# A change to a kernel

A Trainium2 kernel in raw Bass. Each change is traced through the code before it is run; then its result is given, and at the end why.

## The inputs

From the reference program:

~~~python
kernel_name = 'mk_gnn_ffn_d4_gnn_r16_d9afd5'
~~~

The reference program's inputs, by name, type and shape:

~~~text
x: float32 [625, 512]
src: int32 [20000]
dst: int32 [20000]
edge_type_32: int32 [20000]
edge_weight: float32 [20000]
edge_weight1: float32 [20000, 1]
L0_gnn_weight: float32 [8, 512, 512]
L0_gnn_bias: float32 [512]
L0_ffn_Wg: float32 [512, 16]
L0_ffn_bg: float32 [16]
L0_ffn_We: float32 [16, 512, 512]
L0_ffn_be: float32 [16, 512]
L1_gnn_W_conv: float32 [512, 128]
L1_gnn_b_conv: float32 [128]
L1_gnn_W_lin: float32 [128, 512]
L1_gnn_b_lin: float32 [512]
L1_ffn_gate_weight: float32 [1, 512, 8]
L1_ffn_experts: float32 [8, 512, 512]
L2_gnn_bases: float32 [8, 512, 512]
L2_gnn_w_comp: float32 [32, 8]
L2_gnn_h_bias: float32 [512]
L2_ffn_W_ih: float32 [4, 2048, 512]
L2_ffn_W_hh: float32 [4, 2048, 512]
L2_ffn_b_ih: float32 [4, 2048]
L2_ffn_b_hh: float32 [4, 2048]
L2_ffn_W_sel: float32 [4, 1536]
L2_ffn_b_sel: float32 [4]
L3_gnn_W1: float32 [512, 1024]
L3_gnn_att_src1: float32 [4, 256]
L3_gnn_att_dst1: float32 [4, 256]
L3_gnn_b1: float32 [1024]
L3_gnn_W2: float32 [1024, 1024]
L3_gnn_att_src2: float32 [4, 256]
L3_gnn_att_dst2: float32 [4, 256]
L3_gnn_b2: float32 [1024]
L3_gnn_fcW: float32 [1024, 512]
L3_gnn_fcb: float32 [512]
L3_ffn_r_w1: float32 [512, 128]
L3_ffn_r_b1: float32 [128]
L3_ffn_r_w2: float32 [128, 3]
L3_ffn_r_b2: float32 [3]
L3_ffn_wq0: float32 [512, 512]
L3_ffn_wk0: float32 [512, 512]
L3_ffn_wv0: float32 [512, 512]
L3_ffn_wo0: float32 [512, 512]
L3_ffn_wq1: float32 [512, 512]
L3_ffn_wk1: float32 [512, 256]
L3_ffn_wv1: float32 [512, 256]
L3_ffn_wo1: float32 [512, 512]
L3_ffn_wq2: float32 [512, 512]
L3_ffn_wk2: float32 [512, 64]
L3_ffn_wv2: float32 [512, 64]
L3_ffn_wo2: float32 [512, 512]
~~~

## The kernel

This version passes the check below. Parts that the changes do not touch are left out, as marked.

~~~python
from contextlib import ExitStack
import concourse.bass as bass
from concourse import mybir
from concourse.alu_op_type import AluOpType as ALU
F32 = mybir.dt.float32
F16 = mybir.dt.float16
BF16 = mybir.dt.bfloat16
U32 = mybir.dt.uint32
I32 = mybir.dt.int32
ACT = mybir.ActivationFunctionType
X_AXIS = mybir.AxisListType.X
RMAX = bass.bass_isa.ReduceOp.absmax
N = 625
D = 512
R = 125
NT = N // R
KC = D // 128
# ... lines 18 to 24 left out
def allocate(nc, ctx, I):
    B = Buffers()
    B.I = I
    def sb(name, shape, dt):
        return ctx.enter_context(nc.sbuf_tensor(name, shape, dt))
    def sem(name):
        return ctx.enter_context(nc.semaphore(name))
    B.x = sb("x", [R, NT, D], F32)
    B.xn_full = sb("xn", [128, NT * D], F32)
    B.xn = B.xn_full[0:R, :].rearrange("p (j d) -> p j d", j=NT)
    B.xnT = sb("xnT", [128, KC * N], F32)
    B.ident = sb("ident", [128, 128], F32)
    B.iota_h = sb("iota_h", [R, N], F16)
    B.iota_f = sb("iota_f", [R, N], F32)
    B.ones = sb("ones", [128, 128], F32)
    B.zero = sb("zero", [128, 512], BF16)
    B.srci = sb("srci", [R, ET], I32)
    B.w = sb("w", [R, ET], F32)
    B.srcf = sb("srcf", [R, ET], F32)
    B.dstf = sb("dstf", [R, ET], F32)
    B.cnt = sb("cnt", [R, NT, N], F32)
    B.wdeg = sb("wdeg", [R, NT], F32)
    B.stats = sb("ln_stats_sb", [R, NT, 6], F32)
    B.mv = sb("ln_mv", [R, NT, 2], F32)
    B.var = sb("ln_var_sb", [R, NT], F32)
    B.root = sb("ln_root", [R, NT], F32)
    B.rstd = sb("ln_rstd_sb", [R, NT], F32)
    B.bank = [ctx.enter_context(nc.psum_tensor(f"bank{i}", [128, 512], F32)) for i in range(8)]
    B.ln_stats, B.ln_aggr, B.ln_rstd, B.ln_norm, B.ln_turn, B.ln_xnT, B.ln_var, B.ln_sqrt = [
        sem(n) for n in ("ln_stats", "ln_aggr", "ln_rstd", "ln_norm", "ln_turn", "ln_xnT", "ln_var", "ln_sqrt")]
    B.ln_calls = 0
    return B
def load_constants(nc, B):
    I = B.I
    with ExitStack() as ctx:
        loaded = ctx.enter_context(nc.semaphore("const_loaded"))
        block = ctx.enter_context(nc.Block())
        @block.sync
        def _(sp):
            sp.dma_start(B.x[:], I["x"].rearrange("(j p) d -> p j d", p=R)).then_inc(loaded, 16)
            sp.dma_start(B.ident[:], I["c_ident"]).then_inc(loaded, 16)
            sp.wait_ge(loaded, 32)
        @block.vector
        def _(dve):
            nc.vector.memset(B.ones[:], 1.0)
            nc.vector.memset(B.zero[:], 0.0)
        @block.gpsimd
        def _(pool):
            nc.gpsimd.iota(B.iota_f[:], [[1, N]], base=0, channel_multiplier=0,
                           allow_small_or_imprecise_dtypes=True)
            nc.gpsimd.iota(B.iota_h[:], [[1, N]], base=0, channel_multiplier=0,
                           allow_small_or_imprecise_dtypes=True)
# ... lines 77 to 107 left out
        def _(pe):
            for j in range(NT):
                pe.wait_ge(B.ln_norm, base + j + 1)
                for c in range(KC):
                    t = nc.tensor.transpose(B.bank[j][:, c * R:(c + 1) * R],
                                            B.xn[:, j, c * 128:(c + 1) * 128], B.ident[0:R, 0:R])
                t.then_inc(B.ln_turn, 1)
        @block.scalar
        def _(act):
            act.wait_ge(B.ln_var, call + 1)
            nc.scalar.activation(B.root[:], B.var[:], ACT.Sqrt).then_inc(B.ln_sqrt, 1)
            for j in range(NT):
                act.wait_ge(B.ln_turn, base + j + 1)
                nc.scalar.copy(B.xnT[:].rearrange("p (c n) -> p c n", c=KC)[:, :, j * R:(j + 1) * R],
                               B.bank[j][:, 0:KC * R].rearrange("p (c n) -> p c n", c=KC)).then_inc(B.ln_xnT, 1)
def count_edges(nc, ctx, B):
    I = B.I
    def sb(name, shape, dt):
        return here.enter_context(nc.sbuf_tensor(name, shape, dt))
    def sem(name):
        return nc.alloc_semaphore(name)
    (loaded, cast, wsplit, hot_ready, hot_used, wcols, done) = [
        sem("cnt_" + n) for n in "loaded cast wsplit hot_ready hot_used wcols done".split()]
    evac = sem("cnt_evac")
    S = N + 3
    TAIL = S - 512
    with ExitStack() as here:
# ... lines 135 to 139 left out
        block = here.enter_context(nc.Block())
# ... lines 141 to 143 left out
        def _(sp):
            for dst, name in ((B.srci, "src"), (dsti, "dst"), (B.w, "edge_weight")):
                sp.dma_start(dst[:], I[name].rearrange("(p k) -> p k", p=R)).then_inc(loaded, 16)
        @block.vector
        def _(dve):
# ... lines 149 to 174 left out
            for m in range(NT):
                nc.vector.tensor_copy(B.cnt[:, m, 0:512], B.bank[m][0:R, :]).then_inc(evac, 1)
                nc.vector.tensor_copy(B.cnt[:, m, 512:N], tail(m)[:, 0:N - 512]).then_inc(evac, 1)
                nc.vector.tensor_reduce(B.wdeg[:, m:m + 1], tail(m)[:, N - 512:TAIL], X_AXIS, ALU.add).then_inc(evac, 1)
# ... lines 179 to 195 left out
def chebyshev(nc, ctx, B):
    I = B.I
    K = I["L0_gnn_weight"].shape[0]
    def sb(name, shape, dt):
        return here.enter_context(nc.sbuf_tensor(name, shape, dt))
    def sem(name):
        return nc.alloc_semaphore(name)
    (w_loaded0, w_loaded1, bias_loaded, deg_done, dinv_step, row_done, lap_step, xw_done, prod_done, b_ready,
     half_ready, w_used, fin, root_done, rsqrt_step) = [sem("cheb_" + n) for n in (
         "w_loaded0 w_loaded1 bias_loaded deg_done dinv_step row_done lap_step xw_done prod_done b_ready "
         "half_ready w_used fin root_done rsqrt_step").split()]
    w_loaded = (w_loaded0, w_loaded1)
    xnT = B.xnT[:].rearrange("p (c n) -> p c n", c=KC)
    with ExitStack() as here:
# ... lines 210 to 219 left out
        block = here.enter_context(nc.Block())
        @block.sync
        def _(sp):
            sp.dma_start(bias[:], I["L0_gnn_bias"].rearrange("(a d) -> a d", a=1)).then_inc(bias_loaded, 16)
            for i, k in enumerate(reversed(range(K))):
                if i >= 2:
                    sp.wait_ge(w_used, i - 1)
                sp.dma_start(wk[:, i % 2], I["L0_gnn_weight"][k].rearrange("(c p) n -> p c n", p=128)
                             ).then_inc(w_loaded[i % 2], 16)
# ... lines 229 to 276 left out
        def _(act):
            act.wait_ge(dinv_step, 3)
            nc.scalar.activation(root[:], deg[:], ACT.Sqrt).then_inc(root_done, 1)
        @block.tensor
        def _(pe):
# ... lines 282 to 293 left out
            for i, k in enumerate(reversed(range(K))):
                pe.wait_ge(w_loaded[i % 2], 16 * (i // 2 + 1))
# ... lines 296 to 322 left out
def route_expert(nc, ctx, B):
    I = B.I
    EX = I["L0_ffn_Wg"].shape[1]
    def sb(name, shape, dt):
        return here.enter_context(nc.sbuf_tensor(name, shape, dt))
    def sem(name):
        return nc.alloc_semaphore(name)
    (g_loaded, e_loaded, mean_ready, logit_done, top_step, exp_done, picked, gate_ready, gate_wide, gate_kept,
     prod_done) = [sem("route_" + n) for n in (
         "g_loaded e_loaded mean_ready logit_done top_step exp_done picked gate_ready gate_wide gate_kept "
         "prod_done").split()]
    xnT = B.xnT[:].rearrange("p (c n) -> p c n", c=KC)
    with ExitStack() as here:
# ... lines 336 to 338 left out
        be = sb("route_be", [1, D], F32)
# ... lines 340 to 351 left out
        block = here.enter_context(nc.Block())
        @block.sync
        def _(sp):
            sp.dma_start(wg[:], I["L0_ffn_Wg"].rearrange("(c p) e -> p c e", p=128)).then_inc(g_loaded, 16)
            sp.dma_start(bg[:], I["L0_ffn_bg"].rearrange("(a e) -> a e", a=1)).then_inc(g_loaded, 16)
            sp.wait_ge(picked, 1)
            e = sp.value_load(pick[0:1, 0:1], min_val=0, max_val=EX - 1)
            sp.dma_start(we[:], I["L0_ffn_We"].rearrange("e (c p) n -> p (e c) n", p=128)[:, bass.ds(e * KC, KC), :]
                         ).then_inc(e_loaded, 16)
            sp.dma_start(be[:], I["L0_ffn_be"][bass.ds(e, 1), :]).then_inc(e_loaded, 16)
        @block.vector
        def _(dve):
            nc.vector.tensor_reduce(total[:], xnT, X_AXIS, ALU.add).then_inc(top_step, 1)
# ... lines 365 to 386 left out
        def _(act):
            act.wait_ge(top_step, 4)
            nc.scalar.activation(score[:], logit[:], ACT.Exp, bias=neg_top[:], accum_out=total_e[:]
                                 ).then_inc(exp_done, 1)
        @block.tensor
        def _(pe):
# ... lines 393 to 403 left out
            for m in range(NT):
                o = B.bank[m][0:R, :]
                nc.tensor.matmul(o, B.ones[0:1, 0:R], be[:], start=True, stop=False)
                for c in range(KC):
                    last = nc.tensor.matmul(o, xnT[:, c, m * R:(m + 1) * R], we[:, c, :], start=False,
# ... lines 409 to 413 left out
def gcn(nc, ctx, B):
    I = B.I
    H = I["L1_gnn_W_conv"].shape[1]
    def sb(name, shape, dt):
        return here.enter_context(nc.sbuf_tensor(name, shape, dt))
    def sem(name):
        return nc.alloc_semaphore(name)
    (loaded, deg_step, root_done, rsqrt_step, h_done, h_scaled, h_stored, idx_kept, hot_ready,
     hot_used, agg_done, agg_kept, bias_ready, bias_done, out_done) = [sem("gcn_" + n) for n in (
         "loaded deg_step root_done rsqrt_step h_done h_scaled h_stored idx_kept hot_ready "
         "hot_used agg_done agg_kept bias_ready bias_done out_done").split()]
    gathered = [sem(f"gcn_gathered{i}") for i in range(SLOTS)]
    idx_ready = [sem(f"gcn_idx_ready{i}") for i in range(SLOTS // LOT)]
    h_dram = nc.dram_tensor("gcn_h_rows", (N, H), F32, kind="Internal").ap()
    xnT = B.xnT[:].rearrange("p (c n) -> p c n", c=KC)
    with ExitStack() as here:
        wc = sb("gcn_wc", [128, KC, H], F32)
        wl = sb("gcn_wl", [H, D], F32)
        bc = sb("gcn_bc", [H, 1], F32)
        bl = sb("gcn_bl", [1, D], F32)
# ... lines 434 to 444 left out
        block = here.enter_context(nc.Block())
        @block.sync
        def _(sp):
            sp.dma_start(wc[:], I["L1_gnn_W_conv"].rearrange("(c p) h -> p c h", p=128)).then_inc(loaded, 16)
            sp.dma_start(wl[:], I["L1_gnn_W_lin"]).then_inc(loaded, 16)
            sp.dma_start(bc[:], I["L1_gnn_b_conv"].rearrange("(h a) -> h a", a=1)).then_inc(loaded, 16)
            sp.dma_start(bl[:], I["L1_gnn_b_lin"].rearrange("(a d) -> a d", a=1)).then_inc(loaded, 16)
            sp.wait_ge(h_scaled, NT)
            sp.dma_start(h_dram.rearrange("(j p) h -> p j h", p=R), h[:]).then_inc(h_stored, 16)
        @block.gpsimd
        def _(pool):
            pool.wait_ge(h_stored, 16)
            with pool.Fori(1, ET // SLOTS + 1) as g:
                for i in range(SLOTS):
                    if i % LOT == 0:
                        pool.wait_ge(h_stored, 16)
# ... lines 461 to 466 left out
        def _(dve):
# ... lines 468 to 477 left out
            for m in range(NT):
                dve.wait_ge(h_done, m + 1)
# ... lines 480 to 511 left out
        def _(act):
            act.wait_ge(deg_step, 3)
            nc.scalar.activation(root[:], deg[:], ACT.Sqrt).then_inc(root_done, 1)
        @block.tensor
        def _(pe):
            pe.wait_ge(loaded, 64)
            for m in range(NT):
                for c in range(KC):
                    last = nc.tensor.matmul(B.bank[2 + m][0:R, 0:H], xnT[:, c, m * R:(m + 1) * R], wc[:, c, :],
                                            start=(c == 0), stop=(c == KC - 1))
                last.then_inc(h_done, 1)
# ... lines 523 to 549 left out
def choose_experts(nc, ctx, B):
    I = B.I
# ... lines 552 to 554 left out
    def sb(name, shape, dt):
        return here.enter_context(nc.sbuf_tensor(name, shape, dt))
    def sem(name):
        return nc.alloc_semaphore(name)
    (g_loaded, w_loaded0, w_loaded1, logit_done, step, sum_done, gates_ready, gatesT_done, pick_step, taken_ready,
     taken_done, prod_done, added) = [sem("choose_" + n) for n in (
         "g_loaded w_loaded0 w_loaded1 logit_done step sum_done gates_ready gatesT_done pick_step taken_ready "
         "taken_done prod_done added").split()]
    w_loaded = (w_loaded0, w_loaded1)
    xnT = B.xnT[:].rearrange("p (c n) -> p c n", c=KC)
    with ExitStack() as here:
        wg = sb("choose_wg", [128, KC, EX], F32)
        we = sb("choose_we", [128, 2, KC, D], F32)
# ... lines 568 to 579 left out
        block = here.enter_context(nc.Block())
        def over_n(ap):
            return ap.rearrange("p (a e) -> p a e", a=1).to_broadcast((R, NT, EX))
        def over_e(ap):
            return ap.rearrange("p (j a) -> p j a", a=1).to_broadcast((R, NT, EX))
        @block.sync
        def _(sp):
            sp.dma_start(wg[:], I["L1_ffn_gate_weight"].rearrange("a (c p) e -> p (a c) e", p=128)
                         ).then_inc(g_loaded, 16)
            for e in range(EX):
                if e >= 2:
                    sp.wait_ge(prod_done, NT * (e - 1))
                sp.dma_start(we[:, e % 2], I["L1_ffn_experts"][e].rearrange("(c p) n -> p c n", p=128)
                             ).then_inc(w_loaded[e % 2], 16)
        @block.vector
        def _(dve):
# ... lines 596 to 599 left out
            for it in range(SINKHORN_ITERS):
                dve.wait_ge(sum_done, it + 1)
                nc.vector.tensor_reduce(by_e[:], B.bank[6][0:R, 0:NT * EX].rearrange("p (j e) -> p e j", j=NT),
                                        X_AXIS, ALU.add).then_inc(step, 1)
# ... lines 604 to 608 left out
                nc.vector.tensor_reduce(by_n[:], gates[:], X_AXIS, ALU.add).then_inc(step, 1)
# ... lines 610 to 632 left out
            nc.vector.tensor_reduce(last_e[:], order[:], X_AXIS, ALU.max).then_inc(pick_step, 1)
# ... lines 634 to 650 left out
        def _(pe):
            pe.wait_ge(g_loaded, 16)
            for m in range(NT):
                for c in range(KC):
                    last = nc.tensor.matmul(B.bank[5][0:R, m * EX:(m + 1) * EX], xnT[:, c, m * R:(m + 1) * R],
# ... lines 656 to 660 left out
                                 gates[:].rearrange("p j e -> p (j e)"), start=True, stop=True
                                 ).then_inc(sum_done, 1)
            pe.wait_ge(gates_ready, SINKHORN_ITERS + 1)
            for m in range(NT):
                o = B.bank[0][0:EX, m * R:(m + 1) * R] if m < 4 else B.bank[1][0:EX, 0:R]
                last = nc.tensor.transpose(o, gates[:, m, :], B.ident[0:R, 0:R])
            last.then_inc(gatesT_done, 1)
            pe.wait_ge(taken_ready, 1)
            for m in range(NT):
                last = nc.tensor.transpose(B.bank[2][0:R, m * EX:(m + 1) * EX], taken[:, m * R:(m + 1) * R],
                                           B.ident[0:EX, 0:EX])
            last.then_inc(taken_done, 1)
            for e in range(EX):
                pe.wait_ge(w_loaded[e % 2], 16 * (e // 2 + 1))
                for m in range(NT):
                    i = e * NT + m
                    if i >= 8:
                        pe.wait_ge(added, i - 7)
                    elif i == 0:
                        pe.wait_ge(pick_step, 4 + 2 * ROUNDS)
                    for c in range(KC):
                        last = nc.tensor.matmul(B.bank[i % 8][0:R, :], xnT[:, c, m * R:(m + 1) * R],
                                                we[:, e % 2, c, :], start=(c == 0), stop=(c == KC - 1))
                    last.then_inc(prod_done, 1)
GROUP = 16
L2_BASES = 8
def relational(nc, ctx, B):
    with nc.sbuf_tensor("rel_largest", [128, L2_BASES + 2], F32) as largest:
# ... lines 689 to 694 stand in the diff
    NR = I["c_w_compT"].shape[1]
# ... lines 696 to 720 stand in the diff
        mix = sb("rel_mix", [128, GROUP, NR], F32)
        ho = sb("rel_h_sb", [128, 3, Q, D], F32)
# ... lines 723 to 836 stand in the diff
    NR = I["c_w_compT"].shape[1]
    NB = L2_BASES
    def sb(name, shape, dt):
        return here.enter_context(nc.sbuf_tensor(name, shape, dt))
    def sem(name):
        return nc.alloc_semaphore(name)
    (loaded, idx_step, max_step, max_all, scale_step, norm_ready, hi_ready, lo_ready, hot_ready, used, bias_done,
     done) = [sem("sum_" + n) for n in (
         "loaded idx_step max_step max_all scale_step norm_ready hi_ready lo_ready hot_ready used bias_done "
         "done").split()]
    gathered = [sem(f"sum_gathered{i}") for i in range(SLOTS)]
    idx_ready = [sem(f"sum_idx_ready{i}") for i in range(SLOTS // LOT)]
    with ExitStack() as here:
        et = sb("sum_et", [R, ET], I32)
        norm = sb("sum_norm", [R, ET], F32)
        bias = sb("sum_bias", [1, D], F32)
        idxf = sb("sum_idxf", [R, ET], F32)
        idx_all = sb("sum_idx_all", [R, ET + AHEAD * LOT], I32)
        idx = sb("sum_idx", [R, SLOTS], I32)
        rows = sb("sum_rows", [R, SLOTS, D], F32)
        parts = sb("sum_parts", [R, BUFS, 2, D], F16)
        hot = sb("sum_hot", [R, BUFS, N], F16)
        mx = sb("sum_mx", [128, 3], F32)
        mxa = sb("sum_mxa", [128, 3], F32)
        bound = sb("sum_bound", [128, 1], F32)
        expo = sb("sum_expo", [128, 1], I32)
        code = sb("sum_code", [128, 2], I32)
        bits = sb("sum_bits", [128, 2], I32)
        scale, inv = bits[0:R, 0:1].bitcast(F32), bits[0:R, 1:2].bitcast(F32)
        block = here.enter_context(nc.Block())
        @block.sync
        def _(sp):
            sp.dma_start(et[:], I["edge_type_32"].rearrange("(p k) -> p k", p=R)).then_inc(loaded, 16)
            sp.dma_start(norm[:], I["edge_weight1"].rearrange("(p k) a -> p (k a)", p=R)).then_inc(loaded, 16)
            sp.dma_start(bias[:], I["L2_gnn_h_bias"].rearrange("(a d) -> a d", a=1)).then_inc(loaded, 16)
        @block.gpsimd
        def _(pool):
            pool.wait_ge(max_step, 4)
            nc.gpsimd.partition_all_reduce(mxa[:], mx[:], 128, RMAX).then_inc(max_all, 1)
            with pool.Fori(1, ET // SLOTS + 1) as g:
                for i in range(SLOTS):
# ... lines 878 to 880 left out
                    nc.gpsimd.indirect_dma_start(
                        out=rows[:, i, :], out_offset=None, in_=B.rel_h,
# ... lines 883 to 885 left out
        def _(dve):
# ... lines 887 to 890 left out
            nc.vector.scalar_tensor_tensor(out=idxf[:], in0=B.srcf[:], scalar=float(NR), in1=idxf[:],
# ... lines 892 to 898 left out
            nc.vector.tensor_reduce(B.largest[0:R, NB + 1:NB + 2], norm[:], X_AXIS, ALU.max,
                                    apply_absolute_value=True).then_inc(max_step, 1)
            nc.vector.tensor_reduce(mx[:, 0:1], B.largest[:, 0:NB], X_AXIS, ALU.max).then_inc(max_step, 1)
            nc.vector.tensor_copy(mx[:, 1:2], B.largest[:, NB:NB + 1]).then_inc(max_step, 1)
            dve.wait_ge(max_step, 1)
            nc.vector.tensor_copy(mx[:, 2:3], B.largest[:, NB + 1:NB + 2]).then_inc(max_step, 1)
            dve.wait_ge(max_all, 1)
            nc.vector.scalar_tensor_tensor(out=bound[:], in0=mxa[:, 0:1], scalar=float(NB * D), in1=mxa[:, 1:2],
# ... lines 907 to 980 left out
GC = D // 128 * 4
# ... lines 982 to 995 left out
def lstm(nc, ctx, B):
    with ExitStack() as here:
        def sb(name, shape, dt):
            return here.enter_context(nc.sbuf_tensor("lstm_" + name, shape, dt))
        L = Buffers()
# ... lines 1001 to 1005 left out
        L.h = B.xnT
# ... lines 1007 to 1009 left out
def lstm_inputs(nc, ctx, B, L):
    I = B.I
    def sb(name, shape, dt):
        return here.enter_context(nc.sbuf_tensor("xg_" + name, shape, dt))
    def sem(name):
        return nc.alloc_semaphore("xg_" + name)
    (b_loaded, w_bias, bias_step, bias_stored, counts_kept, done, hi_ready, rest_ready, mid_ready, lo_ready, lx_done,
     lx_kept, lx_stored, max_step, max_all, scale_step, scale_ready, high_ready, low_ready) = [sem(n) for n in (
         "b_loaded w_bias bias_step bias_stored counts_kept done hi_ready rest_ready mid_ready lo_ready lx_done "
         "lx_kept lx_stored max_step max_all scale_step scale_ready high_ready low_ready").split()]
    w_loaded = [sem(f"w_loaded{i}") for i in range(2)]
    piece_loaded = [sem(f"piece_loaded{i}") for i in range(PIECES)]
    stored = [sem(f"stored{i}") for i in range(4)]
# ... lines 1023 to 1025 left out
    B.xg = nc.dram_tensor("lstm_xg", (GROUPS, STEPS, 3, 512), BF16, kind="Internal").ap()
    B.bias = nc.dram_tensor("lstm_bias", (GROUPS, 3, 512), BF16, kind="Internal").ap()
    B.lx = nc.dram_tensor("lstm_lx", (STEPS, CELLS), F32, kind="Internal").ap()
    B.cnt_kept = nc.dram_tensor("lstm_cnt", (R, NT, N), F32, kind="Internal").ap()
    xnT = B.xnT[:].rearrange("p (c n) -> p c n", c=KC)
# ... lines 1031 to 1036 left out
    split = L.raw[:].bitcast(F16).rearrange("p n (a k) -> p n a k", a=2)
    with ExitStack() as here:
# ... lines 1039 to 1049 left out
        block = here.enter_context(nc.Block())
        @block.sync
        def _(sp):
# ... lines 1053 to 1056 left out
            sp.dma_start(w[:, 0], I["c_w_ih"][0]).then_inc(w_loaded[0], 16)
            sp.dma_start(B.cnt_kept, B.cnt[:]).then_inc(counts_kept, 16)
            sp.dma_start(w[:, 1], I["c_w_ih"][1]).then_inc(w_loaded[1], 16)
# ... lines 1060 to 1064 left out
            for n in range(2, GROUPS):
                sp.wait_ge(done, NT * (n - 1))
                sp.dma_start(w[:, n % 2], I["c_w_ih"][n]).then_inc(w_loaded[n % 2], 16)
# ... lines 1068 to 1087 left out
        def _(dve):
# ... lines 1089 to 1098 left out
            def take_max(p):
                dve.wait_ge(piece_loaded[p], 16)
                nc.vector.tensor_reduce(mx[:, p:p + 1], L.raw[:, SHIFT + p * PER:SHIFT + (p + 1) * PER, :].rearrange(
                    "p n k -> p (n k)"), X_AXIS, ALU.max, apply_absolute_value=True).then_inc(max_step, 1)
# ... lines 1103 to 1116 left out
            def take_low(n):
                dve.wait_ge(high_ready, n + 1)
                nc.vector.scalar_tensor_tensor(out=split[:, n, 1, :], in0=L.raw[:, n + SHIFT, :], scalar=scale,
# ... lines 1120 to 1133 left out
            for i in range(TILES + 1):
# ... lines 1135 to 1138 left out
                if i == FIRST_MAX + 2 * PIECES:
                    dve.wait_ge(max_step, PIECES)
                    nc.vector.tensor_reduce(mx1[:], mx[:], X_AXIS, ALU.max).then_inc(max_step, 1)
# ... lines 1142 to 1152 left out
        def _(act):
            def keep_hi(i):
# ... lines 1155 to 1159 left out
                nc.scalar.copy(parts[:, i % 4, 0], B.bank[i % 6][0:R, :]).then_inc(hi_ready, 1)
            def keep_mid(i):
                act.wait_ge(rest_ready, i + 1)
                nc.scalar.copy(parts[:, i % 4, 1], rest[:, i % 2]).then_inc(mid_ready, 1)
# ... lines 1164 to 1179 left out
        def _(pe):
            for i in range(TILES):
                n, m = i // NT, i % NT
                if m == 0:
                    pe.wait_ge(w_loaded[n % 2], 16 * (n // 2 + 1))
# ... lines 1185 to 1198 left out
def lstm_steps(nc, ctx, B, L):
    I = B.I
    def sb(name, shape, dt):
        return here.enter_context(nc.sbuf_tensor("step_" + name, shape, dt))
    def sem(name):
        return nc.alloc_semaphore("step_" + name)
    (lx_loaded, counts_back, init, cleared, rows_loaded, rows_ready, bias_loaded, xg_loaded, injected, input_score_ready, score_done, top_ready, picked,
     done_f, done_g, done_i, done_o, summed_f, summed_g, summed_i, summed_o, sig_f, sig_i, tanh_g, sig_o, fc_ready,
     ig_ready, c_ready, tc_ready, h_weight_ready, h_ready, h_hi_ready, h_lo_ready, h_kept) = [sem(n) for n in (
# ... lines 1208 to 1218 left out
    with ExitStack() as here:
# ... lines 1220 to 1233 left out
        block = here.enter_context(nc.Block())
# ... lines 1235 to 1258 left out
        def _(pool):
            def keep(t, n):
                pool.wait_ge(h_ready, n)
                nc.gpsimd.tensor_copy(L.h[:, bass.ds(t * 4, 4)], state[:, 4:8]).then_inc(h_kept, 1)
            keep(0, 1)
            with pool.Fori(1, STEPS) as t:
                keep(t, t + 1)
        @block.scalar
        def _(act):
            def activate(n, ahead=True, last=False):
# ... lines 1269 to 1279 left out
                if ahead:
                    nc.scalar.copy(input_score[:], L.lx[:, bass.ds(n * CELLS, CELLS)]).then_inc(input_score_ready, 1)
# ... lines 1282 to 1362 left out
        def _(dve):
# ... lines 1364 to 1377 left out
            def weigh_h(n):
                dve.wait_ge(sig_o, n)
                nc.vector.tensor_tensor(h_weight[:], L.wsel[:, :, 4:8], act_out[:, 12:16].rearrange(
                    "p (a k) -> p a k", a=1).to_broadcast((128, CELLS, KC)), ALU.mult).then_inc(h_weight_ready, 1)
# ... lines 1382 to 1436 left out
def add_hidden(nc, ctx, B, L):
    turned = nc.alloc_semaphore("hidden_turned")
# ... lines 1439 to 1441 left out
        def _(pe):
            for m in range(NT):
                for c in range(KC):
                    last = nc.tensor.transpose(B.bank[m][0:R, c * 128:(c + 1) * 128], h[:, m * R:(m + 1) * R, c],
                                               B.ident[:])
                last.then_inc(turned, 1)
        @block.vector
        def _(dve):
            for m in range(NT):
                dve.wait_ge(turned, m + 1)
                for c in range(KC):
                    x = B.x[:, m, :].rearrange("p (q c r) -> p q c r", q=4, c=KC)[:, :, c, :]
                    nc.vector.scalar_tensor_tensor(
                        out=x, in0=B.bank[m][0:R, c * 128:(c + 1) * 128].rearrange("p (q r) -> p q r", q=4),
                        scalar=1.0 / H_SCALE, in1=x, op0=ALU.mult, op1=ALU.add)
# ... lines 1457 to 1459 left out
def graph_attention(nc, ctx, B):
    I = B.I
    with ExitStack() as here:
        def sb(name, shape, dt):
            return here.enter_context(nc.sbuf_tensor(name, shape, dt))
# ... lines 1465 to 1471 left out
        xnT = B.xnT[:].rearrange("p (c n) -> p c n", c=KC)
# ... lines 1473 to 1481 left out
        def _(sp):
            sp.dma_start(G.sel[:], B.I["c_sel4"].rearrange("h (a r) -> h a r", a=HEADS)).then_inc(loaded, 16)
            sp.wait_ge(loaded, 16)
        @block.vector
        def _(dve):
            for m in range(NT):
                d = B.cnt[:, m, m * R:(m + 1) * R]
                nc.vector.tensor_tensor(d, d, B.ident[0:R, 0:R], ALU.add).then_inc(looped, 1)
            for m in range(NT):
                dve.wait_ge(looped, m + 1)
                nc.vector.tensor_scalar(G.absent[:, m, :], B.cnt[:, m, :], 0.0, -BIG, ALU.is_equal, ALU.mult)
def gat_layer(nc, ctx, B, G, layer, inT, kc):
    I = B.I
    def sb(name, shape, dt):
        return here.enter_context(nc.sbuf_tensor(f"gat{layer}_" + name, shape, dt))
    def sem(name):
        return nc.alloc_semaphore(f"gat{layer}_" + name)
    (w_loaded, v_loaded, h_done, h_kept, step, a_ready, aT_done, aT_ready, row_done, e_ready, leaked, masked, top_ready,
     exp_ready, p_ready, p_turned, pT_kept_a, pT_kept_v, out_done, scaled, kept) = [sem(n) for n in (
         "w_loaded v_loaded h_done h_kept step a_ready aT_done aT_ready row_done e_ready leaked masked top_ready "
         "exp_ready p_ready p_turned pT_kept_a pT_kept_v out_done scaled kept").split()]
    with ExitStack() as here:
# ... lines 1504 to 1519 left out
        block = here.enter_context(nc.Block())
# ... lines 1521 to 1525 left out
        def _(sp):
            sp.dma_start(w[:], I[f"L3_gnn_W{layer}"].rearrange("(c p) n -> p c n", p=128)).then_inc(w_loaded, 16)
            for i, name in enumerate(("src", "dst")):
                sp.dma_start(att[:, i, :], I[f"L3_gnn_att_{name}{layer}"].rearrange("(a h) d -> a (h d)", a=1)
                             .to_broadcast((R, HH))).then_inc(v_loaded, 16)
            sp.dma_start(bias[:], I[f"L3_gnn_b{layer}"].rearrange("(a d) -> a d", a=1).to_broadcast((R, HH))
                         ).then_inc(v_loaded, 16)
        @block.tensor
        def _(pe):
            pe.wait_ge(w_loaded, 16)
            for m in range(NT):
                for half in range(2):
# ... lines 1538 to 1544 left out
                    last.then_inc(h_done, 1)
# ... lines 1546 to 1587 left out
        def _(act):
            for m in range(NT):
                for half in range(2):
                    i = 2 * m + half
                    act.wait_ge(h_done, i + 1)
                    nc.scalar.copy(G.h[:, m, half * 512:(half + 1) * 512], B.bank[i % 8][0:R, :]).then_inc(h_kept, 1)
# ... lines 1594 to 1631 left out
        def _(dve):
            dve.wait_ge(v_loaded, 48)
            for m in range(NT):
                dve.wait_ge(h_kept, 2 * m + 2)
                for i in range(2):
# ... lines 1637 to 1640 left out
                    nc.vector.tensor_reduce(a[:, i, m, :], prod[:, i, :].rearrange("p (h d) -> p h d", h=HEADS),
                                            X_AXIS, ALU.add).then_inc(a_ready, 1)
# ... lines 1643 to 1651 left out
            def row_max(i):
# ... lines 1653 to 1655 left out
                nc.vector.tensor_reduce(top[:, i % 2:i % 2 + 1], em[:, i % 2, :], X_AXIS, ALU.max).then_inc(top_ready, 1)
# ... lines 1657 to 1696 left out
        def _(pool):
            for i, (hd, m) in enumerate(TILES):
                pool.wait_ge(leaked, i + 1)
                if i >= 2:
                    pool.wait_ge(exp_ready, i - 1)
                nc.gpsimd.tensor_tensor(em[:, i % 2, :], leaky[:, i % 2, :], G.absent[:, m, :], ALU.add
                                        ).then_inc(masked, 1)
def gat_turn(nc, ctx, B, G, layer):
    turned, kept_a, kept_v = [nc.alloc_semaphore(f"gat_turn{layer}_{n}")
                              for n in ("turned", "kept_a", "kept_v")]
    C = HH // 128
    with nc.Block() as block:
        @block.tensor
        def _(pe):
            for c in range(C):
                if c >= 4:
                    pe.wait_ge(kept_a, c - 3)
                    pe.wait_ge(kept_v, c - 3)
# ... lines 1715 to 1720 left out
        def _(act):
            for c in range(C):
                act.wait_ge(turned, c + 1)
                nc.scalar.copy(G.outT[:, c, 0:500], B.bank[2 * (c % 4)][:, 0:500]).then_inc(kept_a, 1)
        @block.vector
        def _(dve):
            for c in range(C):
                dve.wait_ge(turned, c + 1)
                nc.vector.tensor_copy(G.outT[:, c, 500:N], B.bank[2 * (c % 4) + 1][:, 0:R]).then_inc(kept_v, 1)
def gat_head(nc, ctx, B, G):
    I = B.I
# ... lines 1732 to 1736 left out
        block = here.enter_context(nc.Block())
        @block.sync
        def _(sp):
            sp.dma_start(w[:], I["L3_gnn_fcW"].rearrange("(c p) n -> p c n", p=128)).then_inc(loaded, 16)
            sp.dma_start(bias[:], I["L3_gnn_fcb"].rearrange("(a d) -> a d", a=1)).then_inc(loaded, 16)
        @block.tensor
        def _(pe):
            pe.wait_ge(loaded, 32)
            for m in range(NT):
                nc.tensor.matmul(B.bank[m][0:R, :], B.ones[0:1, 0:R], bias[:], start=True, stop=False)
                for c in range(C):
                    last = nc.tensor.matmul(B.bank[m][0:R, :], G.outT[:, c, m * R:(m + 1) * R], w[:, c, :],
                                            start=False, stop=(c == C - 1))
                last.then_inc(done, 1)
        @block.vector
        def _(dve):
            for m in range(NT):
                dve.wait_ge(done, m + 1)
                nc.vector.tensor_tensor(B.x[:, m, :], B.x[:, m, :], B.bank[m][0:R, :], ALU.add)
# ... lines 1756 to 1758 left out
def routed_attention(nc, ctx, B):
    I = B.I
    NK = len(KV)
    def sb(name, shape, dt):
        return here.enter_context(nc.sbuf_tensor("att_" + name, shape, dt))
    def sem(name):
        return nc.alloc_semaphore("att_" + name)
# ... lines 1766 to 1771 left out
    STAGES = 3
    w_loaded = [sem(f"w_loaded{i}") for i in range(STAGES)]
    xnT = B.xnT[:].rearrange("p (c n) -> p c n", c=KC)
# ... lines 1775 to 1807 left out
        block = here.enter_context(nc.Block())
# ... lines 1809 to 2040 left out
        def _(sp):
            sp.dma_start(out.rearrange("(j p) d -> p j d", p=R), B.x[:]).then_inc(stored, 16)
            sp.wait_ge(stored, 16)
def program(nc, I, out):
    with ExitStack() as ctx:
        B = allocate(nc, ctx, I)
# ... lines 2047 to 2094 left out
~~~

## The check

Each version is built for the chip and then run in the instruction-level simulator with its race detector on. The run must end, and the outputs must be finite and agree with the reference within bounds. A version can fail by a data race, a semaphore race, a deadlock, NaN or inf, wrong values, a read of memory that it has not written, or a refusal by the build. The simulator fills memory that was never written with NaN and refuses most reads of bytes that still belong to an earlier tile.

## Change 1, to the kernel above

~~~diff
--- before.py
+++ after.py
@@ -689,6 +689,10 @@
         B.largest = largest
         relational_rows(nc, ctx, B)
         relational_sum(nc, ctx, B)
+def rows_of(m):
+    return min(128, N - 128 * m)
+def groups_of(m):
+    return range(8 * m, min(8 * m + 8, N // GROUP))
 def relational_rows(nc, ctx, B):
     I = B.I
     NB = I["L2_gnn_bases"].shape[0]
@@ -696,25 +700,33 @@
     NG = N // GROUP
     QN = 128 // NR
     Q = GROUP // QN
+    LAST = NT - 1
+    BANKS = 8
     def sb(name, shape, dt):
         return here.enter_context(nc.sbuf_tensor(name, shape, dt))
     def sem(name):
         return nc.alloc_semaphore(name)
-    (w_loaded0, w_loaded1, comp_loaded, mix_ready, z_done, z_kept_a, z_kept_v, z_loaded, h_done, h_kept_a,
-     h_kept_v, last_kept, last_stored, base_looked) = [sem("rel_" + n) for n in (
-         "w_loaded0 w_loaded1 comp_loaded mix_ready z_done z_kept_a z_kept_v z_loaded h_done h_kept_a "
-         "h_kept_v last_kept last_stored base_looked").split()]
-    w_loaded = (w_loaded0, w_loaded1)
-    z_stored = [sem(f"rel_z_stored{i}") for i in range(2)]
+    (comp_loaded, mix_ready, filled, kept_v, kept_a, last_stored, base_looked) = [sem("rel_" + n) for n in (
+        "comp_loaded mix_ready filled kept_v kept_a last_stored base_looked").split()]
+    w_loaded = [sem(f"rel_w_loaded{b}") for b in range(NB)]
+    z_loaded = [sem(f"rel_z_loaded{m}") for m in range(NT)]
+    z_stored = [sem(f"rel_z_stored{i}") for i in range(4)]
     h_stored = [sem(f"rel_h_stored{i}") for i in range(3)]
-    z_dram = nc.dram_tensor("rel_z", (NB, N, D), F32, kind="Internal").ap()
+    z_dram = nc.dram_tensor("rel_z", (NG + 1, NB, GROUP, D), F32, kind="Internal").ap()
     B.rel_h = nc.dram_tensor("rel_h", (N * NR, D), F32, kind="Internal").ap()
     xnT = B.xnT[:].rearrange("p (c n) -> p c n", c=KC)
+    def z_turn(m, b):
+        return b if m == 0 else NB + (m - 1) * (NB + 8 * Q) + b
+    def h_turn(g, q):
+        m = g // 8
+        return (NB + m * (NB + 8 * Q) + (NB if m < LAST else 0)) + (g % 8) * Q + q
+    LAST_TURN = h_turn(NG - 1, Q - 1) + 1
     with ExitStack() as here:
-        wb = sb("rel_bases", [128, 2, KC, D], F32)
-        z = sb("rel_z_sb", [R, 2, NT, D], F32)
-        zg = sb("rel_zg", [128, NG, D], F32)
+        wb = sb("rel_bases", [128, NB, KC, D], F32)
+        z = sb("rel_z_sb", [128, 4, D], F32)
+        zg = sb("rel_zg", [128, 2, 8, D], F32)
         z_last = sb("rel_z_last", [NB, D], F32)
+        h_last = sb("rel_h_last", [NR, D], F32)
         compT = sb("rel_compT", [NB, NR], F32)
         comp_rep = sb("rel_comp_rep", [128, NR], F32)
         same = sb("rel_same", [128, GROUP], F32)
@@ -723,114 +735,156 @@
         block = here.enter_context(nc.Block())
         @block.sync
         def _(sp):
+            def z_rows(m, b):
+                j = z_turn(m, b)
+                sp.wait_ge(kept_a if j % 2 else kept_v, j // 2 + 1)
+                full = len(groups_of(m)) * GROUP
+                sp.dma_start(z_dram[8 * m:8 * m + len(groups_of(m)), b], z[0:full, b % 4, :]
+                             ).then_inc(z_stored[b % 4], 16)
+                if m == LAST:
+                    sp.dma_start(z_dram[NG, b, 0:1, :], z[full:full + 1, b % 4, :]).then_inc(z_stored[b % 4], 16)
+            def z_groups(m):
+                k = len(groups_of(m))
+                for i in range(4):
+                    sp.wait_ge(z_stored[i], 16 * (NB // 4) * (m + 1 + (1 if m == LAST else 0)))
+                sp.dma_start(zg[:, m % 2, 0:k, :], z_dram[8 * m:8 * m + k].rearrange("g b i d -> (b i) g d")
+                             ).then_inc(z_loaded[m], 16)
+                if m == LAST:
+                    sp.dma_start(z_last[:], z_dram[NG, :, 0, :]).then_inc(z_loaded[m], 16)
+            def h_rows(g):
+                sp.wait_ge(kept_v, h_turn(g, Q - 2) // 2 + 1)
+                sp.wait_ge(kept_a, h_turn(g, Q - 1) // 2 + 1)
+                sp.dma_start(B.rel_h[g * GROUP * NR:(g + 1) * GROUP * NR, :].rearrange("(q p) d -> p q d", p=128),
+                             ho[:, g % 3]).then_inc(h_stored[g % 3], 16)
+            sp.dma_start(wb[:, 0], I["L2_gnn_bases"][0].rearrange("(c p) n -> p c n", p=128)).then_inc(w_loaded[0], 16)
+            sp.dma_start(wb[:, 1], I["L2_gnn_bases"][1].rearrange("(c p) n -> p c n", p=128)).then_inc(w_loaded[1], 16)
             sp.dma_start(same[:], I["c_same16"]).then_inc(comp_loaded, 16)
             sp.dma_start(compT[:], I["c_w_compT"]).then_inc(comp_loaded, 16)
+            for b in range(2, NB):
+                sp.dma_start(wb[:, b], I["L2_gnn_bases"][b].rearrange("(c p) n -> p c n", p=128)
+                             ).then_inc(w_loaded[b], 16)
             for b in range(NB):
                 sp.dma_start(comp_rep[b * GROUP:(b + 1) * GROUP, :],
                              I["c_w_compT"][b:b + 1, :].to_broadcast((GROUP, NR))).then_inc(comp_loaded, 16)
-            for b in range(NB):
-                if b >= 2:
-                    sp.wait_ge(z_done, NT * (b - 1))
-                    sp.wait_ge(base_looked, b)
-                sp.dma_start(wb[:, b % 2], I["L2_gnn_bases"][b].rearrange("(c p) n -> p c n", p=128)
-                             ).then_inc(w_loaded[b % 2], 16)
-            for g in range(NG):
-                i = g % 3
-                sp.wait_ge(h_kept_a, g + 1)
-                sp.wait_ge(h_kept_v, g + 1)
-                sp.dma_start(B.rel_h[g * GROUP * NR:(g + 1) * GROUP * NR, :].rearrange("(q p) d -> p q d", p=128),
-                             ho[:, i]).then_inc(h_stored[i], 16)
-            sp.wait_ge(last_kept, 1)
-            sp.dma_start(B.rel_h[NG * GROUP * NR:N * NR, :], z[0:NR, 0, 0, :]).then_inc(last_stored, 16)
+            for m in range(NT):
+                for b in range(NB):
+                    z_rows(m, b)
+                z_groups(m)
+                if m >= 1:
+                    for g in groups_of(m - 1):
+                        h_rows(g)
+            for g in groups_of(LAST):
+                h_rows(g)
+            sp.wait_ge(kept_v if LAST_TURN % 2 == 0 else kept_a, LAST_TURN // 2 + 1)
+            sp.dma_start(B.rel_h[NG * GROUP * NR:N * NR, :], h_last[:]).then_inc(last_stored, 16)
             sp.wait_ge(last_stored, 16)
             for i in range(3):
                 sp.wait_ge(h_stored[i], 16 * ((NG - 1 - i) // 3 + 1))
-        @block.gpsimd
-        def _(pool):
-            for b in range(NB):
-                pool.wait_ge(z_kept_a, 2 * (b + 1))
-                pool.wait_ge(z_kept_v, 3 * (b + 1))
-                pool.dma_start(z_dram[b].rearrange("(j p) d -> p j d", p=R), z[:, b % 2]).then_inc(z_stored[b % 2], 16)
-                pool.wait_ge(z_stored[b % 2], 16 * (b // 2 + 1))
-                pool.dma_start(zg[b * GROUP:(b + 1) * GROUP, :, :],
-                               z_dram[b, 0:NG * GROUP, :].rearrange("(g n) d -> n g d", n=GROUP)
-                               ).then_inc(z_loaded, 16)
-            pool.dma_start(z_last[:], z_dram[:, NG * GROUP, :]).then_inc(z_loaded, 16)
+        def z_free(eng, m, b):
+            j = NB * m + b
+            if j >= 4:
+                twice = 1 if j - 4 >= NB * LAST else 0
+                eng.wait_ge(z_stored[b % 4], 16 * (j // 4 + twice))
         @block.vector
         def _(dve):
-            nc.vector.memset(B.largest[:], 0.0).then_inc(base_looked, 1)
-            dve.wait_ge(comp_loaded, 16 * (2 + NB))
-            dve.wait_ge(base_looked, 1)
-            nc.vector.tensor_reduce(B.largest[:, NB:NB + 1], comp_rep[:], X_AXIS, ALU.max, apply_absolute_value=True)
-            nc.vector.tensor_tensor(mix[:], same[:].rearrange("p (i a) -> p i a", a=1).to_broadcast((128, GROUP, NR)),
-                                    comp_rep[:].rearrange("p (a r) -> p a r", a=1).to_broadcast((128, GROUP, NR)),
-                                    ALU.mult).then_inc(mix_ready, 1)
-            for b in range(NB):
-                dve.wait_ge(w_loaded[b % 2], 16 * (b // 2 + 1))
-                nc.vector.tensor_reduce(B.largest[:, b:b + 1], wb[:, b % 2].rearrange("p c n -> p (c n)"), X_AXIS,
-                                        ALU.max, apply_absolute_value=True).then_inc(base_looked, 1)
-                if b >= 2:
-                    dve.wait_ge(z_stored[b % 2], 16 * (b // 2))
-                for m in range(0, NT, 2):
-                    dve.wait_ge(z_done, NT * b + m + 1)
-                    nc.vector.tensor_copy(z[:, b % 2, m, :], B.bank[(NT * b + m) % 8][0:R, :]).then_inc(z_kept_v, 1)
-            for g in range(NG):
+            def keep_z(m, b):
+                j = z_turn(m, b)
+                z_free(dve, m, b)
+                dve.wait_ge(filled, j + 1)
+                nc.vector.tensor_copy(z[0:rows_of(m), b % 4, :], B.bank[j % BANKS][0:rows_of(m), :]
+                                      ).then_inc(kept_v, 1)
+            def keep_h(g, q):
+                j = h_turn(g, q)
                 if g >= 3:
                     dve.wait_ge(h_stored[g % 3], 16 * (g // 3))
-                dve.wait_ge(h_done, 2 * g + 1)
-                for q in (0, 1):
-                    last = nc.vector.tensor_copy(ho[:, g % 3, q, :], B.bank[(g % 2) * Q + q][:])
-                last.then_inc(h_kept_v, 1)
-            dve.wait_ge(h_done, 2 * NG + 1)
-            nc.vector.tensor_copy(z[0:NR, 0, 0, :], B.bank[(NG % 2) * Q][0:NR, :]).then_inc(last_kept, 1)
+                dve.wait_ge(filled, j + 1)
+                nc.vector.tensor_copy(ho[:, g % 3, q, :], B.bank[j % BANKS][:]).then_inc(kept_v, 1)
+            def look(b):
+                dve.wait_ge(w_loaded[b], 16)
+                nc.vector.tensor_reduce(B.largest[:, b:b + 1], wb[:, b].rearrange("p c n -> p (c n)"), X_AXIS,
+                                        ALU.max, apply_absolute_value=True)
+            nc.vector.memset(B.largest[:], 0.0).then_inc(base_looked, 1)
+            dve.wait_ge(base_looked, 1)
+            for m in range(NT):
+                for b in range(0, NB, 2):
+                    keep_z(m, b)
+                    if m == 0:
+                        look(b)
+                        look(b + 1)
+                if m == 0:
+                    dve.wait_ge(comp_loaded, 16 * (2 + NB))
+                    nc.vector.tensor_reduce(B.largest[:, NB:NB + 1], comp_rep[:], X_AXIS, ALU.max,
+                                            apply_absolute_value=True)
+                    nc.vector.tensor_tensor(
+                        mix[:], same[:].rearrange("p (i a) -> p i a", a=1).to_broadcast((128, GROUP, NR)),
+                        comp_rep[:].rearrange("p (a r) -> p a r", a=1).to_broadcast((128, GROUP, NR)),
+                        ALU.mult).then_inc(mix_ready, 1)
+                if m >= 1:
+                    for g in groups_of(m - 1):
+                        for q in range(0, Q, 2):
+                            keep_h(g, q)
+            for g in groups_of(LAST):
+                for q in range(0, Q, 2):
+                    keep_h(g, q)
+            dve.wait_ge(filled, LAST_TURN + 1)
+            nc.vector.tensor_copy(h_last[:], B.bank[LAST_TURN % BANKS][0:NR, :]).then_inc(kept_v, 1)
         @block.scalar
         def _(act):
-            for b in range(NB):
-                if b >= 2:
-                    act.wait_ge(z_stored[b % 2], 16 * (b // 2))
-                for m in range(1, NT, 2):
-                    act.wait_ge(z_done, NT * b + m + 1)
-                    nc.scalar.copy(z[:, b % 2, m, :], B.bank[(NT * b + m) % 8][0:R, :]).then_inc(z_kept_a, 1)
-            for g in range(NG):
+            def keep_z(m, b):
+                j = z_turn(m, b)
+                z_free(act, m, b)
+                act.wait_ge(filled, j + 1)
+                nc.scalar.copy(z[0:rows_of(m), b % 4, :], B.bank[j % BANKS][0:rows_of(m), :]).then_inc(kept_a, 1)
+            def keep_h(g, q):
+                j = h_turn(g, q)
                 if g >= 3:
                     act.wait_ge(h_stored[g % 3], 16 * (g // 3))
-                act.wait_ge(h_done, 2 * g + 2)
-                for q in (2, 3):
-                    last = nc.scalar.copy(ho[:, g % 3, q, :], B.bank[(g % 2) * Q + q][:])
-                last.then_inc(h_kept_a, 1)
+                act.wait_ge(filled, j + 1)
+                nc.scalar.copy(ho[:, g % 3, q, :], B.bank[j % BANKS][:]).then_inc(kept_a, 1)
+            for m in range(NT):
+                for b in range(1, NB, 2):
+                    keep_z(m, b)
+                if m >= 1:
+                    for g in groups_of(m - 1):
+                        for q in range(1, Q, 2):
+                            keep_h(g, q)
+            for g in groups_of(LAST):
+                for q in range(1, Q, 2):
+                    keep_h(g, q)
         @block.tensor
         def _(pe):
-            for b in range(NB):
-                pe.wait_ge(w_loaded[b % 2], 16 * (b // 2 + 1))
-                for m in range(NT):
-                    i = NT * b + m
-                    if i >= 8:
-                        pb, pm = (i - 8) // NT, (i - 8) % NT
-                        if pm % 2:
-                            pe.wait_ge(z_kept_a, 2 * pb + pm // 2 + 1)
-                        else:
-                            pe.wait_ge(z_kept_v, 3 * pb + pm // 2 + 1)
+            def bank_free(j):
+                if j >= BANKS:
+                    pe.wait_ge(kept_a if j % 2 else kept_v, (j - BANKS) // 2 + 1)
+            def multiply(m):
+                for b in range(NB):
+                    j = z_turn(m, b)
+                    if m == 0:
+                        pe.wait_ge(w_loaded[b], 16)
+                    bank_free(j)
                     for c in range(KC):
-                        last = nc.tensor.matmul(B.bank[i % 8][0:R, :], xnT[:, c, m * R:(m + 1) * R],
-                                                wb[:, b % 2, c, :], start=(c == 0), stop=(c == KC - 1))
-                    last.then_inc(z_done, 1)
-            pe.wait_ge(mix_ready, 1)
-            pe.wait_ge(z_kept_a, 2 * NB)
-            pe.wait_ge(z_kept_v, 3 * NB)
-            pe.wait_ge(z_loaded, 16 * (NB + 1))
-            for g in range(NG):
-                if g >= 2:
-                    pe.wait_ge(h_kept_v, g - 1)
-                    pe.wait_ge(h_kept_a, g - 1)
-                for q in range(Q):
-                    last = nc.tensor.matmul(B.bank[(g % 2) * Q + q][:],
-                                            mix[:, q * QN:(q + 1) * QN, :].rearrange("p i r -> p (i r)"),
-                                            zg[:, g, :], start=True, stop=True)
-                    if q % 2:
-                        last.then_inc(h_done, 1)
-            pe.wait_ge(h_kept_v, NG - 1)
-            nc.tensor.matmul(B.bank[(NG % 2) * Q][0:NR, :], compT[:], z_last[:], start=True, stop=True
-                             ).then_inc(h_done, 1)
+                        last = nc.tensor.matmul(B.bank[j % BANKS][0:rows_of(m), :],
+                                                xnT[:, c, 128 * m:128 * m + rows_of(m)], wb[:, b, c, :],
+                                                start=(c == 0), stop=(c == KC - 1))
+                    last.then_inc(filled, 1)
+            def combine(m):
+                pe.wait_ge(mix_ready, 1)
+                pe.wait_ge(z_loaded[m], 32 if m == LAST else 16)
+                for g in groups_of(m):
+                    for q in range(Q):
+                        j = h_turn(g, q)
+                        bank_free(j)
+                        nc.tensor.matmul(B.bank[j % BANKS][:],
+                                         mix[:, q * QN:(q + 1) * QN, :].rearrange("p i r -> p (i r)"),
+                                         zg[:, m % 2, g % 8, :], start=True, stop=True).then_inc(filled, 1)
+            multiply(0)
+            for m in range(1, NT):
+                multiply(m)
+                combine(m - 1)
+            combine(LAST)
+            bank_free(LAST_TURN)
+            nc.tensor.matmul(B.bank[LAST_TURN % BANKS][0:NR, :], compT[:], z_last[:], start=True, stop=True
+                             ).then_inc(filled, 1)
 BUFS = 4
 def relational_sum(nc, ctx, B):
     I = B.I
~~~

### Trace

1. Hunks in order.
 - New helpers `rows_of(m)` and `groups_of(m)`.
 - The semaphores now include `filled`, `kept_v`, `kept_a`, `w_loaded[8]`, `z_loaded[5]`, `z_stored[4]` and `h_stored[3]`.
 - `z_dram` becomes (NG+1, NB, GROUP, D). `z_turn` and `h_turn` number the PSUM uses.
 - `wb` becomes [128, 8, 4, 512], `z` [128, 4, 512], `zg` [128, 2, 8, 512], and `h_last` is new.
 - SP takes all DMAs and the gpsimd block goes.
 - Vector takes even turns, scalar odd turns, and tensor interleaves `multiply(m)` with `combine(m-1)`.

2. Constants. N=625, NT=5, NB=8, GROUP=16, NG=39. The removed copies used q 0 to 3, so Q=4, QN=4, NR=32. `rows_of` gives 128 four times, then 113. `groups_of(4)` is 32..38, seven groups or 112 rows, leaving node 624 at row 112.

3. Turn numbering. z(0) is 0..7 and z(1) is 8+0+b = 8..15. h of groups 0..7 is 8+0+8 = 16..47. z(2) is 48..55, h(1) 56..87, z(3) 88..95, h(2) 96..127, z(4) 128..135 and h(3) 136..167. For m=4 the extra NB drops: 8+160 = 168..195. LAST_TURN is 196. The PE order multiply(0), multiply(1), combine(0), ..., combine(4), last visits exactly 0..196. No turn is skipped or repeated.

4. Are the kept counts equal to the turn ordinals? Every z and h base is even, so the parity of j is the parity of b or q. Vector takes b = 0,2,4,6 and q = 0,2 in the same m order as PE; scalar takes the odd ones. Even turn j is therefore kept_v increment j//2+1. Evens 0..194 make 98, and turn 196 makes 99, which SP waits for as 196//2+1. `bank_free(16)` waits kept_v 5, the copy of turn 8 out of bank 0. `bank_free(195)` waits kept_a 187//2+1 = 94, turn 187, bank 3. A bank is rewritten only after its reader finished, and read only after `filled` reaches j+1, an increment attached to the last matmul. The Trainium skill's PSUM page says matmuls complete in program order, so the count names the right turn. No bank conflict appears.

5. Are the `z` slots free when rewritten? `z_free` uses j=8m+b and waits 16*(j//4+twice) on slot b%4. At j=4 it waits 16, the store of j=0. At j=16 it waits 64, four stores. At j=35 it waits 128, eight stores. At j=36 the slot has nine main stores plus one tail-row store, 160; the code gives 9+1 = 10, also 160. Both LAST stores are thus covered. The two DMAs share a semaphore, a case where the skill's DMA page warns of mixed partial increments; here no wait lies between 128 and 160, nor between 160 and 192, so only full counts are awaited.

6. z_groups waits. At m=0 it is 32 per slot, two stores. At m=3 it is 128. At m=4 it is 16*2*6 = 192, ten main plus two tail stores. All DRAM writes have landed before `zg` and `z_last` are loaded, as the DMA ordering rule demands. `z_loaded[4]` reaches 32 from its two loads and PE waits for 32.

7. Can `zg` half 0 be overwritten under PE at m=2? SP first ran `h_rows` for groups 0..7 at m=1; the last waits on kept turns 46 and 47. Those copies followed combine(0)'s matmuls, so its reads are complete. For m=3 the groups 8..15 gate half 1, and for m=4 groups 16..23 gate half 0. Closed by SP's order.

8. `ho` slots. g=3 waits h_stored[0] 16. g=8 waits h_stored[2] 32, groups 2 and 5. g=38 waits h_stored[2] 192, groups 2..35, twelve of them. The next store on a slot needs both engines' copies of that group, hence both waits already passed. The final waits are 16*13 = 208 for each slot, thirteen groups apiece.

9. Does the interleaving deadlock? SP at m=1 needs turns 8..15, which PE fills before combine(0). It then stores h groups 0..7 while vector and scalar wait for g-3. keep_z(2,4) needs z_rows(2,0), which SP issues after h_rows(7); turns 46 and 47 precede it on both copy engines. combine(0) needs mix_ready, which vector reaches after keep_z(0,6), whose wait is on z_rows(0,2), with no dependence on combine. At the tail, PE finishes combine(3), then combine(4), while SP drains h_rows(24..31) and then 32..38. No cycle is found.

10. Constants and `largest`. comp_loaded totals 2+8 DMAs = 160, awaited by vector before `mix`; mix_ready therefore carries compT to PE as well. The memset of `B.largest` is followed by a wait on base_looked before any `look`. Each `look` waits w_loaded[b] 16. `wb` is never rewritten, so the removed base_looked guard has nothing left to protect.

11. Values. Row p of tile m is node 128m+p, that is group 8m+p//16, member p%16. The store to z_dram[8m:8m+8, b] walks group then member, in the same order as partitions 0..127. The load "(b i) g d" merges b stride 16*512 with i stride 512, a legal merge, and matches comp_rep's b*16+i layout. Node 624 goes from row 112 to z_dram[39, b, 0], then z_last, then rel_h rows 19968..19999. xnT columns 512..624 exist.

12. Unwritten bytes. z_dram[39, :, 1:] is neither written nor read. For m=4, zg columns 0..6 are loaded and g%8 stays at or below 6. The bank reads of 113 rows match the 113 written, and `h_last` reads 32 rows.

13. Build. The four sized tensors went from 16+20+78 = 114 KiB to 64+8+32+2 = 106 KiB, so space shrinks. Semaphores go from 19 to 27 in this phase; the total and any recycling are in lines left out. The z store pairs a [8,16,512] DRAM pattern with a [128,512] SBUF pattern; element counts are equal (7*16 = 112 for the last), and the Trainium skill does not state a refusal of unlike shapes. Operands start at partition 0, or 112 for a DMA only.

14. Weighing. Slot reuse, banks, DRAM ordering, counts and layout all close. The riskiest new access is the `zg[:, m % 2]` reload over combine(m-2), closed by `h_rows` standing before it in SP's order. What remains is a possible build objection to unlike DMA shapes or the semaphore total, neither shown. A pass is the forecast.

Verdict before the run: it passes the check (chance of passing: 84 in 100).

### Result

The version passed the check. It also gave the right result on a Trainium2 chip.

## Why change 1 passed

A near version failed with a semaphore race:

~~~text
SemaphoreRace: SP (I-2604) increments semaphore 114:rel_z_loaded from 16 to 32 and is not ordered after PE (I-3483)'s wait for it >= 16, which can be met by SP (I-2583) (incremented it to 16) and also by this update: on hardware the wait may pass after either.
~~~

From that version to this one:

~~~diff
--- before.py
+++ after.py
@@ -707,7 +707,8 @@
     def sem(name):
         return nc.alloc_semaphore(name)
-    (comp_loaded, mix_ready, filled, kept_v, kept_a, z_loaded, last_stored, base_looked) = [sem("rel_" + n) for n in (
-        "comp_loaded mix_ready filled kept_v kept_a z_loaded last_stored base_looked").split()]
+    (comp_loaded, mix_ready, filled, kept_v, kept_a, last_stored, base_looked) = [sem("rel_" + n) for n in (
+        "comp_loaded mix_ready filled kept_v kept_a last_stored base_looked").split()]
     w_loaded = [sem(f"rel_w_loaded{b}") for b in range(NB)]
+    z_loaded = [sem(f"rel_z_loaded{m}") for m in range(NT)]
     z_stored = [sem(f"rel_z_stored{i}") for i in range(4)]
     h_stored = [sem(f"rel_h_stored{i}") for i in range(3)]
@@ -748,7 +749,7 @@
                     sp.wait_ge(z_stored[i], 16 * (NB // 4) * (m + 1 + (1 if m == LAST else 0)))
                 sp.dma_start(zg[:, m % 2, 0:k, :], z_dram[8 * m:8 * m + k].rearrange("g b i d -> (b i) g d")
-                             ).then_inc(z_loaded, 16)
+                             ).then_inc(z_loaded[m], 16)
                 if m == LAST:
-                    sp.dma_start(z_last[:], z_dram[NG, :, 0, :]).then_inc(z_loaded, 16)
+                    sp.dma_start(z_last[:], z_dram[NG, :, 0, :]).then_inc(z_loaded[m], 16)
             def h_rows(g):
                 sp.wait_ge(kept_v, h_turn(g, Q - 2) // 2 + 1)
@@ -869,5 +870,5 @@
             def combine(m):
                 pe.wait_ge(mix_ready, 1)
-                pe.wait_ge(z_loaded, 16 * (m + 1 + (1 if m == LAST else 0)))
+                pe.wait_ge(z_loaded[m], 32 if m == LAST else 16)
                 for g in groups_of(m):
                     for q in range(Q):
~~~

The easiest place to break is the completion of the `zg` loads. SP's `z_groups(0)` and `z_groups(1)` can be in flight together. The second waits only on `z_stored`, whose stores follow turns 8 to 15. PE fills those turns in `multiply(1)`, before `combine(0)` waits for its load.

In the near version both loads incremented one `z_loaded`, and PE waited for 16 with `16 * (m + 1 + ...)`. The message names that wait at PE (I-3483), met by SP (I-2583), with SP (I-2604) taking the count from 16 to 32 unordered. Only m = 0 gives a wait for 16, so these are `combine(0)` and the loads of `z_groups(0)` and `z_groups(1)`.

The rule is in the message. The DMA skill page gives the physical reason: parts of two loads can add up to 16 before the first has landed whole.

This version has `z_loaded[m]` with `then_inc(z_loaded[m], 16)`, and PE waits `32 if m == LAST else 16`. Each load group has its own count. The last group's two loads share one, but PE waits only for their full sum. Reuse of the `zg` halves is ordered separately, by `h_rows` ahead of the later `z_groups` on SP.

The trace in hindsight. The forecast was right. Step 6 touches the deciding point but checks only the 32 of `z_loaded[4]`. It never asks whether loads of different m can share a count, so the risk that broke the near version is closed only in passing. Step 14 ranks the `zg` reload first; steps 7 and 14 close that one correctly.

Step 13 is false in "Operands start at partition 0, or 112 for a DMA only": the `comp_rep` DMAs start at `b * GROUP`, so 0, 16, up to 112. These recounted numbers hold: 196 for LAST_TURN, 160 and 192 for `z_stored`, and 19 against 27 semaphores. Step 13's doubts about unlike DMA shapes and the semaphore total are both settled by the pass.

To carry over. When a change lets one queue issue a later DMA load before the consumer has passed its wait for an earlier load, check that the two loads do not increment the same semaphore, or that the later load is issued only after the earlier load's full count has arrived, or that the consumer waits only for the full sum of all that can be in flight.
